# A change to a kernel

A Trainium2 kernel in raw Bass. Each change is traced through the code before it is run; then its result is given, and at the end why.

## The inputs

The reference program's inputs, by name, type and shape:

~~~text
x: float32 [2, 1024, 256]
ctx_1024: float32 [2, 77, 256]
fside_1x16xSxS2_0: float32 [1, 16, 1024, 77]
mask_BxS2_bk0: bool [2, 77]
g_xattn: float32 [4]
g_ffn: float32 [4]
L0_xattn_Wq: float32 [256, 256]
L0_xattn_bq: float32 [256]
L0_xattn_Wk: float32 [256, 256]
L0_xattn_bk: float32 [256]
L0_xattn_Wv: float32 [256, 256]
L0_xattn_bv: float32 [256]
L0_xattn_Wp: float32 [256, 256]
L0_xattn_bp: float32 [256]
L0_ffn_W_fc: float32 [1024, 256]
L0_ffn_b_fc: float32 [1024]
L0_ffn_A_fc: float32 [16, 256]
L0_ffn_B_fc: float32 [1024, 16]
L0_ffn_W_proj: float32 [256, 1024]
L0_ffn_b_proj: float32 [256]
L0_ffn_A_proj: float32 [16, 1024]
L0_ffn_B_proj: float32 [256, 16]
L1_xattn_W_a: float32 [256, 256]
L1_xattn_W_p: float32 [100, 256]
L1_xattn_V_p: float32 [1, 100]
L1_ffn_ln_g: float32 [256]
L1_ffn_ln_b: float32 [256]
L1_ffn_w_qkv_l: float32 [256, 1536]
L1_ffn_w_out_l: float32 [512, 256]
L1_ffn_null_q: float32 [256]
L1_ffn_rt_q: float32 [1, 256]
L1_ffn_rt_kv: float32 [1, 256]
L1_ffn_rms_g: float32 [256]
L1_ffn_w_q_h: float32 [256, 512]
L1_ffn_w_kv_h: float32 [256, 8, 128]
L1_ffn_null_kv: float32 [2, 8, 64]
L1_ffn_w_out_h: float32 [512, 256]
L2_xattn_w_sim: float32 [768]
L2_xattn_b_sim: float32 [1]
L2_xattn_W_qv: float32 [1024, 256]
L2_xattn_b_qv: float32 [256]
L2_ffn_wf: float32 [256, 256]
L2_ffn_uf: float32 [256, 256]
L2_ffn_bf: float32 [256]
L2_ffn_wi: float32 [256, 256]
L2_ffn_ui: float32 [256, 256]
L2_ffn_bi: float32 [256]
L2_ffn_wc: float32 [256, 256]
L2_ffn_uc: float32 [256, 256]
L2_ffn_bc: float32 [256]
L2_ffn_wo: float32 [256, 256]
L2_ffn_uo: float32 [256, 256]
L2_ffn_bo: float32 [256]
L2_ffn_in_c: float32 [256]
L3_xattn_q_w: float32 [256, 256]
L3_xattn_q_b: float32 [256]
L3_xattn_k_w: float32 [256, 256]
L3_xattn_k_b: float32 [256]
L3_xattn_v_w: float32 [256, 256]
L3_xattn_v_b: float32 [256]
L3_xattn_o_w: float32 [256, 256]
L3_xattn_o_b: float32 [256]
L3_ffn_gate_w: float32 [16, 256]
L3_ffn_w1: float32 [16, 256, 128]
L3_ffn_w3: float32 [16, 256, 128]
L3_ffn_w2: float32 [16, 128, 256]
~~~

## The kernel

This version passes the check below. Parts that the changes do not touch are left out, as marked.

~~~python
from contextlib import ExitStack
import numpy as np
import concourse.bass as bass
from concourse import mybir
F32 = mybir.dt.float32
BF16 = mybir.dt.bfloat16
U8 = mybir.dt.uint8
I32 = mybir.dt.int32
ALU = mybir.AluOpType
ACT = mybir.ActivationFunctionType
AX = mybir.AxisListType
P = 128
B, S, D = 2, 1024, 256
NT = B * S // P
HT = S // P
# ... lines 16 to 29 left out
HC = HDH // P
# ... lines 31 to 60 left out
        self.eng, self.sem, self.base, self.k, self.i, self.per = eng, sem, 0, 0, None, 0
    def link(self, ins):
        ins.then_inc(self.sem, 1)
        self.k += 1
        if self.i is None:
            self.eng.wait_ge(self.sem, self.base + self.k)
        else:
            self.eng.wait_ge(self.sem, self.i * self.per + (self.base + self.k))
# ... lines 69 to 111 left out
def done(layer, name):
    total = 0
    for each, count in TOTALS[name].items():
        if each == layer:
            return total
        total += count
def build(nc, ins, out):
    ctx = ExitStack()
    with ctx:
# ... lines 121 to 123 left out
        def sem(name):
            if name not in sems:
                sems[name] = ctx.enter_context(nc.semaphore(name))
            return sems[name]
        x = sb("x", [P, NT, D])
        hall = sb("hall", [P, NT, D])
        work = sb("work", [P, 9216])
        stats = sb("stats", [P, NT, 6])
        mean = sb("mean", [P, NT, 1])
# ... lines 133 to 186 left out
        hflat = hall[:, :, :].rearrange("p t d -> p (t d)")
# ... lines 188 to 195 left out
        def keep_busy(count, bank):
            for _ in range(count):
# ... lines 198 to 225 left out
        def mask_bias_sp(sp):
# ... lines 227 to 231 left out
            for n in range(HT):
                sp.wait_ge(sem("G_bias_free"), n + 1)
                sp.dma_start(masked_bias[n], BIAS_OUT).then_inc(sem("G_bias_out"), 16)
                if n + 1 < HT:
                    fetch(n + 1)
        def mask_bias_pool(pool):
            for n in range(HT):
                pool.wait_ge(sem("G_bias_in0"), 16 * (n + 1))
                if n:
                    pool.wait_ge(sem("G_bias_out"), 16 * n)
# ... lines 242 to 251 left out
        def heads16_pe(pe, L):
# ... lines 253 to 307 left out
            def scores(g):
# ... lines 309 to 319 left out
                for c in range(DC):
                    at = c * HPT * SC
                    for j in range(S_TILES):
                        rows = slice(j * HB32, (j + 1) * HB32)
# ... lines 324 to 420 left out
        def heads16_act(act, L):
            s = lambda n: sem(n if n in TOTALS else f"{L}_{n}")
            w = pk[L]
            def take_q(n, co):
                act.wait_ge(s("q_ps"), max(nth(n, 2, co), 2) + done(L, "q_ps"))
                nc.scalar.activation(A["qT"][:, n % 2, co, :], ps[:, Q_BANK, q_at(n, co):q_at(n, co) + D], ACT.Identity,
                                     bias=w["bq"][:, co:co + 1], scale=HD16 ** -0.5).then_inc(s("q_ready"), 1)
            def normed(n):
                for b in range(B):
                    t = n + b * HT
                    nc.scalar.activation(A["xn"][:, b, :], x[:, t, :], ACT.Identity, bias=A["nm"][:, t, :],
                                         scale=rstd[:, t, :]).then_inc(s("xn_ready"), 1)
# ... lines 433 to 435 left out
            def exps(k):
                p = weights_of(L, k)
                sub = A["sub"][:, k % 2, :].rearrange("p (h s) -> p h s", h=HPC)
                if L == "A":
                    act.wait_ge(s("sub_ready"), k + 1 + done(L, "sub_ready"))
                    nc.scalar.activation(A["em"][:, k % NU, :], A["mx"][:, k % 2, :], ACT.Exp,
                                         scale=-1.0).then_inc(s("em_ready"), 1)
                    nc.scalar.activation(p[:, :, 0:SC], sub, ACT.Exp).then_inc(s("em_ready"), 1)
                    act.wait_ge(s("em_ready"), 2 * k + 1)
                    nc.scalar.activation(p[:, :, SC], A["em"][:, k % NU, :], ACT.Copy, scale=0.0, bias=1.0).then_inc(s("p_ready"), 1)
# ... lines 446 to 451 left out
            def take_values():
                act.wait_ge(s("kv_ps"), 2 + done(L, "kv_ps"))
                for b in range(B):
# ... lines 455 to 457 left out
                    else:
                        a = nc.scalar.activation(vs, v, ACT.Copy, scale=keep[:, b:b + 1])
# ... lines 460 to 571 left out
        def heads16_dve(dve, L):
# ... lines 573 to 578 left out
            def normed(n):
                for b in range(B):
                    t = n + b * HT
                    ve.tensor_scalar(A["xn"][:, b, :], x[:, t, :], mean[:, t, :], rstd[:, t, :],
                                     ALU.subtract, ALU.mult).then_inc(s("xn_ready"), 1)
            def below(tiles):
                nm, mean_, rstd_ = (by_batch(v[:, :, 0])[:, :, tiles] for v in (A["nm"], mean, rstd))
# ... lines 586 to 679 left out
        FIRST, REST, WHOLE = slice(0, 2), slice(2, HT), slice(0, HT)
        B_EARLY, B_LATE = slice(0, HT - 1), slice(HT - 1, HT)
        def by_batch(v):
            return v.rearrange("p (b t) -> p b t", b=B)
        def first_stats(tiles):
            for b in range(B):
                for t in range(tiles.start, tiles.stop):
                    chain_dve.loose(nc.vector.bn_stats(stats[:, b * HT + t, :], x[:, b * HT + t, :]))
            chain_dve.settle()
        def norm_var_dve(dve, tiles):
            link, ve = chain_dve.link, nc.vector
            m0, m1, v0, v1 = (by_batch(stats[:, :, k])[:, :, tiles] for k in (1, 4, 2, 5))
            half, t1 = (by_batch(small[:, a:a + NT])[:, :, tiles] for a in (256, 272))
            mean_, rstd_ = (by_batch(v[:, :, 0])[:, :, tiles] for v in (mean, rstd))
# ... lines 694 to 700 left out
        def norm_std_dve(dve, L, tiles):
            rstd_ = by_batch(rstd[:, :, 0])[:, :, tiles]
            dve.wait_ge(sem("std"), 1 + done(L, "std"))
            chain_dve.link(nc.vector.reciprocal(rstd_, rstd_))
        def norm_dve(dve, L, tiles=WHOLE):
            norm_var_dve(dve, tiles)
            norm_std_dve(dve, L, tiles)
        def norm_act(act, L, tiles=WHOLE):
            rstd_ = by_batch(rstd[:, :, 0])[:, :, tiles]
# ... lines 710 to 721 left out
        def ffn_quant_pool(pool, q):
# ... lines 723 to 726 left out
            scale, inv, high, low = (small[:, c + k:c + k + 1] for c in (302, 306, 312, 314))
            if q == 0:
                pool.wait_ge(sem("B_inv"), 1)
            if step == 0:
                link(gp.tensor_scalar(d, w, inv, MAGIC, ALU.mult, ALU.add))
                link(gp.tensor_scalar(d, d, -MAGIC, scale, ALU.add, ALU.mult))
# ... lines 733 to 741 left out
        def ffn_scale_dve():
            link, ve = chain_dve.link, nc.vector
            scale, inv, high, low = (small[:, c:c + 2] for c in (302, 306, 312, 314))
            link(ve.tensor_scalar(scale, ABSMAX_ALL, 1.0 / 127.0, 0.0, ALU.mult, ALU.add))
            link(ve.reciprocal(inv, scale))
            link(ve.tensor_scalar(high, scale, 127.0, None, ALU.mult))
            ve.tensor_scalar(low, scale, -128.0, None, ALU.mult).then_inc(sem("B_inv"), 1)
# ... lines 749 to 760 left out
        def ffn_normed_dve(n):
            for b in range(B):
                t = n + b * HT
                nc.vector.tensor_scalar(BW["xn"][:, b, :], x[:, t, :], mean[:, t, :], rstd[:, t, :],
                                        ALU.subtract, ALU.mult).then_inc(sem("xn_ready"), 1)
        band = [slice(j * HB32, j * HB32 + RANK) for j in range(4)]
# ... lines 767 to 857 left out
        CG, CN = 2, HT // 2
        CT = B * CN
        CW = carve([("xn", (2, B, D)), ("xnT", (2, DC, B * P)), ("hidT", (B * P,)), ("keys", (DC, B * SC)), ("score", (CG, B, CN, SC)),
                    ("step", (CT, SC + 1)), ("count", (CT, SC)), ("e", (CG, CT, SC)), ("dist", (CG, CT, SC)), ("aT", (2, 4 * P)),
# ... lines 862 to 864 left out
        def local_normed_dve(n):
            for b in range(B):
                t = ctile(n, b)
                nc.vector.tensor_scalar(CW["xn"][:, n % 2, b, :], x[:, t, :], mean[:, t, :], rstd[:, t, :],
                                        ALU.subtract, ALU.mult).then_inc(sem("xn_ready"), 1)
        CW["waT"] = CW["aT"].rearrange("p a b -> p (a b)")[:, 0:DC * D].rearrange("p (c n) -> p c n", c=DC)
        def local_pe(pe):
# ... lines 872 to 878 left out
            def keys_ctx():
                pe.wait_ge(sem("C_keys_ready"), 1)
                for co in range(DC):
                    for qi in range(DC):
                        mm = nc.tensor.matmul(ps[:, 7, co * B * SC:(co + 1) * B * SC], CW["waT"][:, qi, co * P:(co + 1) * P],
                                              ctxT[:, qi, :], start=qi == 0, stop=qi == DC - 1)
                mm.then_inc(sem("s_ps"), 1)
            def turn_x(n):
                for b in range(B):
                    pe.wait_ge(sem("xn_ready"), n * B + b + 1 + done("C", "xn_ready"))
                    for c in range(DC):
                        mm = nc.tensor.transpose(ps[:, n % 2, c * D + b * P:c * D + (b + 1) * P],
                                                 CW["xn"][:, n % 2, b, c * P:(c + 1) * P], ident)
                mm.then_inc(sem("xT_ps"), 1)
            def project_x(n):
                pe.wait_ge(sem("xT_ready"), n + 1 + done("C", "xT_ready"))
                for c in range(DC):
                    mm = nc.tensor.matmul(ps[0:PSZ, 2, 0:B * P], w["wp"][:, c * PSZ:(c + 1) * PSZ], CW["xnT"][:, n % 2, c, :],
# ... lines 897 to 902 left out
                for b in range(B):
                    for c in range(DC):
                        mm = nc.tensor.matmul(ps[:, 3 + n % 2, b * SC:(b + 1) * SC], CW["xnT"][:, n % 2, c, b * P:(b + 1) * P],
                                              CW["keys"][:, c, n // CN * SC:(n // CN + 1) * SC], start=c == 0, stop=c == DC - 1)
                pe.wait_ge(sem("C_hid_ready"), n + 1)
                for b in range(B):
                    mm = nc.tensor.matmul(ps[:, 3 + n % 2, B * SC + b:B * SC + b + 1], CW["hidT"][0:PSZ, b * P:(b + 1) * P],
                                          w["vp"][0:PSZ, :], start=True, stop=True)
                mm.then_inc(sem("s_ps"), 1)
            def turn_a(g, r):
                for k in range(4):
                    mm = nc.tensor.transpose(ps[0:SC, (6, 2)[r], k * P:(k + 1) * P],
                                             CW["dist"][:, g, (k % B) * CN + 2 * r + k // B, :], ident)
                mm.then_inc(sem("aT_ps"), 1)
            def weigh(g, r):
# ... lines 918 to 920 left out
                for k in range(4):
                    nc.tensor.matmul(ps[:, C_Y_BANK[g][r][k // B], k % B * D:(k % B + 1) * D],
                                     CW["aT"][0:SC, r, k * P:(k + 1) * P], ctxN[:, g, :],
# ... lines 924 to 939 left out
        def local_act(act):
            def take_x(n):
                act.wait_ge(sem("xT_ps"), n + 1 + done("C", "xT_ps"))
                nc.scalar.copy(CW["xnT"][:, n % 2], ps[:, n % 2, :].rearrange("p (c n) -> p c n", c=DC)).then_inc(sem("xT_ready"), 1)
            act.wait_ge(sem("s_ps"), 1 + done("C", "s_ps"))
            nc.scalar.copy(CW["waT"], ps[:, 7, :].rearrange("p (c n) -> p c n", c=DC)).then_inc(sem("C_keys_ready"), 1)
            take_x(0)
            act.wait_ge(sem("s_ps"), 2 + done("C", "s_ps"))
            nc.scalar.copy(CW["keys"], ps[:, 7, 0:DC * B * SC].rearrange("p (c n) -> p c n", c=DC)).then_inc(sem("C_keys_ready"), 1)
            norm_act(act, "C1", B_LATE)
            def take_hidden(n):
                act.wait_ge(sem("C_hid_ps"), n + 1)
                nc.scalar.activation(CW["hidT"][0:PSZ, :], ps[0:PSZ, 2, 0:B * P], ACT.Tanh).then_inc(sem("C_hid_ready"), 1)
            def take_score(n):
                act.wait_ge(sem("s_ps"), n + 3 + done("C", "s_ps"))
                nc.scalar.copy(CW["score"][:, n // CN, :, n % CN, :],
                               ps[:, 3 + n % 2, 0:B * SC].rearrange("p (b s) -> p b s", b=B))
                nc.scalar.activation(CW["ez"][:, n // CN, :, n % CN], ps[:, 3 + n % 2, B * SC:B * SC + B], ACT.Exp,
                                     scale=-1.0).then_inc(sem("C_ez_ready"), 1)
            def gauss(g):
                act.wait_ge(sem("C_d2_ready"), g + 1)
                nc.scalar.activation(CW["dist"][:, g], CW["dist"][:, g], ACT.Square).then_inc(sem("C_gauss_ready"), 1)
                act.wait_ge(sem("C_gauss_ready"), 2 * g + 1)
                nc.scalar.activation(CW["dist"][:, g], CW["dist"][:, g], ACT.Exp, scale=-0.5).then_inc(sem("C_gauss_ready"), 1)
            def exps(g):
                act.wait_ge(sem("C_sc_ready"), g + 1)
                nc.scalar.activation(CW["e"][:, g], CW["e"][:, g], ACT.Exp).then_inc(sem("C_e_ready"), 1)
            def take_aT(g, r):
# ... lines 968 to 970 left out
                nc.scalar.copy(CW["aT"][0:SC, r, :], ps[0:SC, (6, 2)[r], :]).then_inc(sem("aT_ready"), 1)
# ... lines 972 to 982 left out
            def late(g):
                if g == 0:
                    gauss(1)
                elif g == 3:
                    exps(1)
                elif g == 5:
                    take_aT(1, 0)
                    take_aT(1, 1)
            return late
        def local_dve(dve):
            link, ve = chain_dve.link, nc.vector
            pos = CW["pos"]
            iota = pk["C"]["iota"].rearrange("p (o s) -> p o s", o=1).to_broadcast([P, CT, SC])
            edge = CW["edge"].rearrange("p (o s) -> p o s", o=1).to_broadcast([P, CT, SC + 1])
            over_s = lambda v, n=SC: v.rearrange("p (t o) -> p t o", o=1).to_broadcast([P, CT, n])
            dve.wait_ge(sem("C_in"), LOADS["C"])
            def counts(g):
                ez = CW["ez"][:, g].rearrange("p b n -> p (b n)")
# ... lines 1001 to 1003 left out
                link(ve.tensor_scalar(pos[:, 1, :], pos[:, 0, :], float(SC), None, ALU.mult))
                ve.tensor_tensor(CW["dist"][:, g], iota, over_s(pos[:, 1, :]), ALU.subtract).then_inc(sem("C_d2_ready"), 1)
                link(ve.tensor_scalar(pos[:, 2, :], pos[:, 1, :], MAGIC, None, ALU.add))
                link(ve.tensor_scalar(pos[:, 2, :], pos[:, 2, :], MAGIC, None, ALU.subtract))
                link(ve.tensor_tensor(pos[:, 3, :], pos[:, 2, :], pos[:, 1, :], ALU.is_gt))
                link(ve.tensor_tensor(pos[:, 2, :], pos[:, 2, :], pos[:, 3, :], ALU.subtract))
                link(ve.tensor_tensor(CW["step"], edge, over_s(pos[:, 2, :], SC + 1), ALU.subtract))
                link(ve.tensor_scalar(CW["step"], CW["step"], 0.0, float(WIN), ALU.max, ALU.min))
                link(ve.tensor_tensor(CW["count"], CW["step"][:, :, 1:SC + 1], CW["step"][:, :, 0:SC], ALU.subtract))
            def shifted(g):
                e = CW["e"][:, g]
                link(ve.tensor_scalar(e, CW["count"], 0.0, NEG, ALU.is_equal, ALU.mult))
# ... lines 1016 to 1025 stand in the diff
                e, rs = CW["e"][:, g], CW["rs"][:, g, :]
                link(ve.tensor_tensor(e, e, CW["count"], ALU.mult))
                link(ve.tensor_reduce(rs, e, AX.X, ALU.add))
                link(ve.reciprocal(rs, rs))
                link(ve.tensor_scalar(rs, rs, gates[:, 1:2], None, ALU.mult))
            def update(g, r, k):
                col = k % B * CN + 2 * r + k // B
                t = ctile(g * CN + 2 * r + k // B, k % B)
                if k % B == 0:
                    dve.wait_ge(sem("y_ps"), (2 * g + r) * 4 + k + B + done("C", "y_ps"))
                add = ve.scalar_tensor_tensor(out=x[:, t, :], in0=ps[:, C_Y_BANK[g][r][k // B], k % B * D:(k % B + 1) * D],
                                              scalar=CW["rs"][:, g, col:col + 1], in1=x[:, t, :], op0=ALU.mult, op1=ALU.add)
                if g == 0:
                    link(add)
                    ve.bn_stats(stats[:, t, :], x[:, t, :]).then_inc(sem("x_new"), 1)
                else:
                    add.then_inc(sem("x_new"), 1)
            link(ve.memset(CW["edge"][:, 0:1], NEG))
            link(ve.tensor_scalar(CW["edge"][:, 1:SC], pk["C"]["iota"][:, 0:SC - 1], 3.0, None, ALU.add))
            link(ve.memset(CW["edge"][:, SC:SC + 1], -NEG))
            for n in range(HT - 2):
                dve.wait_ge(sem("xT_ps"), n + 1 + done("C", "xT_ps"))
                local_normed_dve(n + 2)
# ... lines 1049 to 1064 stand in the diff
            return late
        EW = carve([("xn", (2, B, D)), ("hqT", (2, DC * B * P)), ("ehT", (2, DC * B * P)), ("aT", (3, B * P)), ("RT", (DC, B * SC)),
                    ("srow", (B * SC,)), ("sim", (HT, B, SC)), ("mx", (HT, B)), ("sum", (HT, B)), ("wgt", (B, HT)), ("wr", (B, HT)),
                    ("wrm", (B, HT)), ("m", (2, B)), ("c4", (2, B)), ("rs", (B,)), ("hcrow", (B * D,)), ("pick", (1,)), ("hc", (DC, B)),
                    ("w14", (B, DC, D)), ("tmp", (B, D)), ("cw", (B, D))])
        ET = hflat.rearrange("p (n c b t) -> p n c b t", n=HT, c=DC, b=B)
        EHALF = HT // 2
        HC_BANK, HC_COL_BANK, ROW_BANK, CW_BANK = 6, 7, 2, 3
        def sim_pe(pe):
# ... lines 1074 to 1221 left out
                nc.vector.tensor_scalar(EW["RT"][:, c, :], ctxT[:, c, :], w["w3"][:, c:c + 1], w["w1"][:, c:c + 1],
                                        ALU.mult, ALU.add).then_inc(sem("E_step"), 1)
        def sim_dve(dve):
# ... lines 1225 to 1232 left out
            def normed(n):
                if n >= 2:
                    dve.wait_ge(sem("xT_ps"), nth(n - 2, 1, 0) + done("E", "xT_ps"))
                for b in range(B):
                    t = n + b * HT
                    ve.tensor_scalar(EW["xn"][:, n % 2, b, :], x[:, t, :], mean[:, t, :], rstd[:, t, :],
# ... lines 1239 to 1289 left out
            link(ve.tensor_tensor(EW["wrm"], EW["wr"], by_t(mean), ALU.mult))
# ... lines 1291 to 1400 left out
        def rnn_act(act):
# ... lines 1402 to 1406 left out
            def gates_of(s, b):
                for g in range(3):
                    act.wait_ge(sem("F_z_ps"), s * 6 + b * 3 + g + 1)
                    for co in range(DC):
                        a = nc.scalar.activation(GW["gate"][:, b, g, co * FJ * P:(co + 1) * FJ * P],
                                                 ps[:, 1 + 3 * b + g, co * FJ * P:(co + 1) * FJ * P],
                                                 ACT.Tanh, bias=GW["bias"][:, b, g * DC + co:g * DC + co + 1],
                                                 scale=0.5 if g < 2 else 1.0)
# ... lines 1415 to 1428 left out
        def rnn_dve(dve):
# ... lines 1430 to 1441 left out
            def normed(s):
                if s:
                    dve.wait_ge(sem("xT_ps"), s * FJ + done("F", "xT_ps"))
                for j in range(FJ):
                    for b in range(B):
                        t = s * FJ + j + b * HT
                        ve.tensor_scalar(GW["xn"][:, j, b, :], x[:, t, :], mean[:, t, :], rstd[:, t, :],
# ... lines 1449 to 1493 left out
        RT = carve([("s", (NG, HT)), ("u", (NG, HT)), ("sc", (NG, HT)), ("pos", (NG, HT)), ("one", (NG, HT)), ("sel", (NG, HT)),
                    ("mark_pad", (2 * NG, PAD + HT)), ("cum0", (2 * NG, PAD + HT)), ("cum1", (2 * NG, PAD + HT)), ("pre", (2 * NG, HT)),
                    ("k", (NG,)), ("left", (NG,)), ("found", (NG, 2)),
                    ("ssq", (NT,)), ("scale", (NT,)), ("oneq", (NT,)), ("unsel", (NT,)),
                    ("flow", (P,)), ("group", (NR,)), ("turned", (NR,)), ("which", (NG,)), ("col", (6,)),
                    ("above", (NR,)), ("need", (1,)), ("count", (1,)), ("rung", (1,)), ("pair", (2,)), ("bits", (2,)), ("field", (6,))], route)
# ... lines 1500 to 1508 left out
        LW = carve([("qT", (HC, S)), ("p", (2, 4, 2 * P)), ("pT", (2, 8 * P)), ("oT", (HC, P)), ("nm", (2, 4)), ("sum", (2, 4)),
# ... lines 1510 to 1514 left out
        LW["junk"] = LW["p"].rearrange("p (j c) h n -> p j c (h n)", c=1)[:, :, 0, 0:2 * D].rearrange("p j (k n) -> p j k n", k=2)
# ... lines 1516 to 1523 left out
        DEV = small[:, 400:400 + 3 * NT].rearrange("p (k n) -> p k n", k=3)
# ... lines 1525 to 1538 left out
        GATHERED = [hall[:, b * NSLOT // P:(b + 1) * NSLOT // P, :] for b in range(B)]
# ... lines 1540 to 1545 left out
        LN2 = float(np.log(2.0))
# ... lines 1547 to 1550 left out
        QK_BANK = [1, 2, 3, 4, 7, 0]
# ... lines 1552 to 1555 left out
        def light_dve(dve, local_late):
# ... lines 1557 to 1559 left out
            def deviations(b):
                tiles = slice(b * HT, (b + 1) * HT)
                m0, m1, v0, v1 = (stats[:, tiles, k] for k in (1, 4, 2, 5))
                half, var, mean_ = small[:, 256:256 + NT][:, tiles], small[:, 272:272 + NT][:, tiles], mean[:, tiles, 0]
# ... lines 1564 to 1569 left out
                link(ve.tensor_scalar(DEV[:, 0, tiles], var, EPS, None, ALU.add))
                link(ve.tensor_scalar(DEV[:, 1, tiles], var, 1.0 + EPS, EPS * EPS, ALU.mult, ALU.add))
                ve.tensor_scalar(DEV[:, 2, tiles], var, float(D), None, ALU.mult).then_inc(sem("var"), 1)
                dve.wait_ge(sem("std"), b + 1 + done("D", "std"))
                link(ve.reciprocal(DEV[:, 0:2, tiles], DEV[:, 0:2, tiles]))
            sT, eT, flow = LW["sT"][0:NR], LW["eT"][0:NR], RT["flow"][0:NR]
            group, turned, which = RT["group"][0:NR], RT["turned"][0:NR], RT["which"][0:NR]
            m, c, th, part, ln, kv = (RT["col"][0:NR, j:j + 1] for j in range(6))
            level = sT[:, P:P + 1]
            power, fraction = (SHARE_BITS[0:NR, j:j + 1] for j in range(2))
            keff = [min(k * FETCH, SEQ_CAP) for k in (NQ, NKV)]
            def normed(n):
                if n % HT >= 2:
                    dve.wait_ge(sem("xT_ps"), n - 1 + done("D", "xT_ps"))
                ve.tensor_scalar(light_xn(n), x[:, n, :], mean[:, n, :], DEV[:, 1, n:n + 1],
# ... lines 1585 to 1592 stand in the diff
                        ve.scalar_tensor_tensor(out=LW["junk"][:, t % 2, k, :], in0=x[:, t, :], scalar=mean[:, t, :], in1=r[rt],
                                                op0=ALU.subtract, op1=ALU.mult,
                                                accum_out=s_cols[:, t + k * NT, :]).then_inc(sem("D_h_read"), 1)
            def row_scales():
# ... lines 1597 to 1608 stand in the diff
                link(ve.tensor_scalar(RT["oneq"], flat32(RT["one"])[:, 0:NT], gates[:, 5:6], None, ALU.mult))
                link(ve.memset(RT["mark_pad"], 0.0))
            def route_setup():
                level0 = [float(np.log(np.float32(S)) - np.log(np.float32(k))) for k in keff]
                for rr, k in enumerate((NQ, NKV)):
                    link(ve.memset(RT["k"][:, rr * B:(rr + 1) * B], float(k)))
                link(ve.tensor_reduce(which, ident[0:NR, 0:NR].rearrange("p (g t) -> p g t", g=NG), AX.X, ALU.add))
                wide = which.rearrange("p (g o) -> p g o", o=1).to_broadcast([NR, NG, HT])
                half = group.rearrange("p (g t) -> p g t", g=NG)
# ... lines 1618 to 1637 left out
            def rounds(first, count):
                for k in range(first, first + count):
# ... lines 1640 to 1658 left out
            def search_setup():
                link(ve.tensor_reduce(lane, pk["const"]["before"], AX.X, ALU.add))
                link(ve.tensor_scalar(lane, lane, -1.0, float(P - 1), ALU.mult, ALU.add))
# ... lines 1662 to 1667 left out
                link(ve.memset(RT["need"][0:B * QUAD], float(NQ)))
                link(ve.memset(RT["need"][B * QUAD:P], float(NKV)))
                link(ve.memset(low, 0.0))
                link(ve.tensor_copy(cand, RT["field"][:, 0:1]))
            def search(r):
# ... lines 1673 to 1675 left out
                link(ve.tensor_scalar(COUNTED, SCORES, cand, 0.0, ALU.is_ge, ALU.add, accum_out=RT["count"]))
                link(ve.transpose(turned_, RT["count"].to_broadcast([P, NR])))
                link(ve.scalar_tensor_tensor(out=RT["group"], in0=turned_, scalar=RT["need"], in1=RT["above"], op0=ALU.is_ge, op1=ALU.mult,
                                             accum_out=step))
                link(ve.tensor_scalar(RT["pair"][:, 0:1].bitcast(I32), step, float(2 ** (SEARCH_BITS - (r + 1) * SEARCH_STEP)), None, ALU.mult))
# ... lines 1681 to 1720 left out
            def token_pairs():
                link(ve.tensor_copy(slots16, pk["const"]["slots"]))
                link(ve.tensor_scalar(token16[:, :, 0], pk["const"]["slots"][:, 0:NT], float(P), lane, ALU.mult, ALU.add))
# ... lines 1724 to 1730 left out
            def take_columns(b):
# ... lines 1732 to 1736 left out
                for h in range(2):
                    ve.tensor_scalar(tokens[:, b, h, :], pairs[:, KC:, 0], -float(b * S + h * 512), None, ALU.add).then_inc(sem("D_slots"), 1)
# ... lines 1739 to 1767 left out
            def row_max(n, u):
                dve.wait_ge(sem("s_ps"), nth(n, 2, u) + done("D", "s_ps"))
                ve.tensor_reduce(LW["nm"][:, u, :], ps[:, 1 + 2 * u:3 + 2 * u, :].rearrange("p k (h s) -> p (k h) s", h=2),
                                 AX.X, ALU.max, negate=True).then_inc(sem("D_nm_ready"), 1)
            def weigh_sum(n, u):
                dve.wait_ge(sem("p_ready"), nth(n, 2, u) + done("D", "p_ready"))
                ve.reciprocal(LW["rs"][:, u, :], LW["sum"][:, u, :]).then_inc(sem("rs_ready"), 1)
# ... lines 1775 to 1814 left out
                if more:
                    row_max(n + 1, 1)
                between(b, i, 1)
            for b in range(B):
                if b == 0:
                    dve.wait_ge(sem("x_new"), HT + done("C", "x_new"))
                    deviations(0)
                    for i in range(HT):
# ... lines 1823 to 1836 stand in the diff
                    for i in range(HT // 2, SPELLS):
                        spell_start(i)
                        rounds(i * SPELL, SPELL)
                    final_scores()
                    search_setup()
                blocked_windows(b)
                for j in range(NV // 2):
                    take_v(b, j)
                row_max(b * HT, 0)
# ... lines 1846 to 1865 left out
        def light_act(act, local_late):
            w = pk["D"]
            eT, sT = LW["eT"][0:NR], LW["sT"][0:NR]
# ... lines 1869 to 1875 left out
            def take_x(n):
# ... lines 1877 to 1880 left out
                for lo, hi, at in spans:
                    for c in range(DC):
                        a = nc.scalar.activation(LB["xnT"][:, c, at:at + hi - lo], light_xT_ps(n)[:, c * P + lo:c * P + hi],
                                                 ACT.Identity, scale=w["lng"][:, c:c + 1], bias=w["lnb"][:, c:c + 1])
                a.then_inc(sem("xT_ready"), 1)
            def take_qk(b, g):
                act.wait_ge(sem("D_k_ps"), nth(b, NQK, g))
                bank = QK_BANK[g % len(QK_BANK)]
                if g < len(QGROUPS):
                    c, half = QGROUPS[g]
                    a = nc.scalar.activation(LW["qT"][:, c, half * 512:(half + 1) * 512], ps[:, bank, :], ACT.Copy, scale=DH ** -0.5)
# ... lines 1892 to 1895 left out
            def take_pT(n, u):
                act.wait_ge(sem("pT_ps"), nth(n, 2, u) + done("D", "pT_ps"))
                nc.scalar.copy(LW["pT"][:, u, :].rearrange("p (k n) -> p k n", k=2), ps[:, 5:7, :]).then_inc(sem("pT_ready"), 1)
            def exps(n, u):
                act.wait_ge(sem("D_nm_ready"), nth(n, 2, u))
                for h in range(4):
                    a = nc.scalar.activation(LW["p"][:, u, h, :], ps[:, 1 + 2 * u + h % 2, h // 2 * D:(h // 2 + 1) * D],
                                             ACT.Exp, bias=LW["nm"][:, u, h % 2 * 2 + h // 2:h % 2 * 2 + h // 2 + 1],
                                             accum_out=LW["sum"][:, u, h:h + 1])
                a.then_inc(sem("p_ready"), 1)
            def take_o(n, u):
                act.wait_ge(sem("o_ps"), nth(n, 2, u) + done("D", "o_ps"))
                nc.scalar.copy(LW["oT"][:, 2 * u:2 * u + 2, :].rearrange("p c n -> p (c n)"),
# ... lines 1909 to 1925 left out
            def take_deviations(b):
                tiles = slice(b * HT, (b + 1) * HT)
                act.wait_ge(sem("var"), b + 1 + done("D", "var"))
                nc.scalar.activation(DEV[:, :, tiles], DEV[:, :, tiles], ACT.Sqrt).then_inc(sem("std"), 1)
            take_deviations(0)
            for b in range(B):
                if b == 0:
                    for i in range(HT):
                        take_x(i)
                for g in range(NQK):
# ... lines 1936 to 1942 stand in the diff
                            route_exp(HT // 2 + g // 4)
                        else:
                            route_ln()
                            act.wait_ge(sem("D_y_shift"), SPELLS + 1)
                            nc.scalar.activation(eT[:, 0:P], eT[:, 0:P], ACT.Exp).then_inc(sem("D_sc"), 1)
                exps(b * HT, 0)
                for i in range(HT):
                    tile(b, i)
        def light_pool(pool):
            def share(n, u):
                pool.wait_ge(sem("rs_ready"), nth(n, 2, u) + done("D", "rs_ready"))
                for half in range(2):
                    heads = slice(2 * half, 2 * half + 2)
                    nc.gpsimd.tensor_tensor(LW["p"][:, u, heads, :], LW["p"][:, u, heads, :],
                                            LW["rs"][:, u, heads].rearrange("p (h o) -> p h o", o=1).to_broadcast([P, 2, 2 * P]),
# ... lines 1958 to 1978 left out
        def light_pe(pe, local_late):
# ... lines 1980 to 1990 left out
            def project_qk(b, g):
                if g == 0:
                    pe.wait_ge(sem("xT_ready"), b * HT + HT + done("D", "xT_ready"))
                if b and g == QK_BANK.index(0):
                    pe.wait_ge(sem("D_x_light"), b * HT)
                if b == 0 and QK_BANK[g % len(QK_BANK)] in (3, 7) and g >= len(QK_BANK):
                    pe.wait_ge(sem("x_new"), (HT + 4 if QK_BANK[g % len(QK_BANK)] == 3 else NT) + done("C", "x_new"))
                if g >= len(QK_BANK):
                    pe.wait_ge(sem("D_k_ready"), nth(b, NQK, g - len(QK_BANK)))
                bank = QK_BANK[g % len(QK_BANK)]
# ... lines 2001 to 2019 left out
            def scores(b, i, u):
                n = b * HT + i
                for pos in range(2):
# ... lines 2023 to 2026 left out
                    for wnd in range(2):
# ... lines 2028 to 2032 left out
                        for k in range(2):
                            hd, half = 4 * u + 2 * pos + k, slice(k * DH, (k + 1) * DH)
                            mm = nc.tensor.matmul(ps[wnd * WINDOW:(wnd + 1) * WINDOW, 1 + 2 * u + k, pos * D + lo:pos * D + hi],
                                                  LW["qT"][half, hd // 2, i * P + wnd * WINDOW:i * P + (wnd + 1) * WINDOW],
# ... lines 2037 to 2039 left out
            def turn_p(n, u):
                if n or u:
                    pe.wait_ge(sem("pT_ready"), nth(n, 2, u) - 1 + done("D", "pT_ready"))
                for h in range(4):
                    if h % 2 == 0:
                        pe.wait_ge(sem("pn_ready"), nth(n, 4, 2 * u + h // 2) + done("D", "pn_ready"))
                    for k in range(2):
                        m = 2 * h + k
                        mm = nc.tensor.transpose(ps[:, 5 + m // 4, m % 4 * P:(m % 4 + 1) * P],
                                                 LW["p"][:, u, h, k * P:(k + 1) * P], ident)
                mm.then_inc(sem("pT_ps"), 1)
            def weigh_v(n, i, u):
# ... lines 2052 to 2054 left out
                for pair in range(2):
                    for k in range(2):
                        for j in range(2):
                            h = 2 * pair + j
                            hd = 4 * u + h
                            mm = nc.tensor.matmul(ps[j * DH:(j + 1) * DH, 7, u * D + pair * P:u * D + (pair + 1) * P],
                                                  LB["v"][:, (i + k) % HT, hd * DH:(hd + 1) * DH],
                                                  LW["pT"][:, u, (2 * h + k) * P:(2 * h + k + 1) * P], start=k == 0, stop=k == 1,
                                                  skip_group_check=True)
                mm.then_inc(sem("o_ps"), 1)
            def project(n):
# ... lines 2066 to 2076 left out
                for c in range(HC):
                    if c % 2 == 0:
                        pe.wait_ge(sem("on_ready"), nth(n, 2, c // 2) + done("D", "on_ready"))
                    mm = nc.tensor.matmul(ps[:, 0, 0:D], LW["oT"][:, c, :], w["wout"][:, c * D:(c + 1) * D],
# ... lines 2081 to 2119 left out
            for b in range(B):
# ... lines 2121 to 2123 left out
                for g in range(NQK):
                    if b == 0 and g == len(QK_BANK):
                        pe.wait_ge(sem("D_k_ready"), len(QK_BANK))
                        local_late()
                    project_qk(b, g)
                if b == 0:
                    pe.wait_ge(sem("D_h_read"), 2 * NT + 1)
# ... lines 2131 to 2137 left out
                    project_v(b, j)
                pe.wait_ge(sem("D_v_ready"), nth(b, NV, NV // 2))
                if b == 1:
                    pe.wait_ge(sem("D_sc"), 1)
                    nc.tensor.transpose(ps[:, 0, 0:NR], LW["eT"][0:NR, 0:P], ident[0:NR, 0:NR]).then_inc(sem("D_sT_ps"), 1)
                pe.wait_ge(sem("D_v_ready"), nth(b, NV, NV - 1))
                for i in range(HT):
                    tile(b, i)
                weigh_v(b * HT + HT - 1, HT - 1, 1)
# ... lines 2147 to 2155 stand in the diff
            sp.wait_ge(sem("D_scaled"), NT)
            sp.dma_start(hall_rows.rearrange("(t p) d -> p t d", p=P), hall[:, :, :]).then_inc(sem("rows_out"), 16)
            sp.wait_ge(sem("D_sc"), 1)
            sp.dma_start(score_rows, LW["eT"][0:NR, 0:P]).then_inc(sem("rows_out"), 16)
            sp.wait_ge(sem("rows_out"), 32)
            for g in range(NG):
                sp.dma_start(SCORES[g * QUAD:(g + 1) * QUAD, :],
                             score_rows[g * HT:(g + 1) * HT].rearrange("r n -> (r n)").partition_broadcast(QUAD)).then_inc(sem("D_row"), 16)
# ... lines 2164 to 2244 left out
        def heavy_act(act):
            w = pk["D"]
            def take_keys_in(b):
                act.wait_ge(sem("D_gather_ps"), 2 * b + 1)
                for c in range(DC):
                    nc.scalar.activation(HB["xkT"][:, c, :], ps[:, c, :], ACT.Copy,
                                         scale=w["rmsg"][:, c:c + 1]).then_inc(sem("D_gT"), 1)
            def take_queries_in(b):
                act.wait_ge(sem("D_gather_ps"), 2 * b + 2)
                for c in range(DC):
                    nc.scalar.activation(HB["xqT"][:, c, :], ps[:, 2, c * NQ:(c + 1) * NQ], ACT.Copy,
                                         scale=w["rmsg"][:, c:c + 1]).then_inc(sem("D_gT"), 1)
# ... lines 2257 to 2259 left out
            def take_q(b):
                for j in range(2):
                    act.wait_ge(sem("D_qh_ps"), nth(b, 2, j))
                    nc.scalar.activation(HWK["qT"][:, 2 * j:2 * j + 2, :], ps[:, 4 + j, :].rearrange("p (c n) -> p c n", c=2), ACT.Copy,
                                         scale=DH ** -0.5).then_inc(sem("D_qh"), 1)
# ... lines 2265 to 2298 left out
        def heavy_pe(pe):
# ... lines 2300 to 2349 left out
            def scores(b, u):
                qc, c = HUNITS[u]
                for j in range(2):
                    half = slice(j * DH, (j + 1) * DH)
# ... lines 2354 to 2469 left out
        FIRST_T = NT // 2
        NJT = (B * S * TOP + NE * (P - 1)) // P
# ... lines 2472 to 2583 left out
        def moe_act(act):
            act.wait_ge(sem("H_step"), 1)
            for t in range(NT):
                nc.scalar.activation(hall[:, t, :], x[:, t, :], ACT.Identity, bias=MW["nm"][:, t:t + 1],
                                     scale=rstd[:, t, :]).then_inc(sem("xn_ready"), 1)
            act.wait_ge(sem("H_step"), 3)
            nc.scalar.activation(MW["pr"], MW["pr"], ACT.Exp)
            for t in range(NT):
# ... lines 2592 to 2594 left out
                nc.scalar.activation(HOT_HI[:, t % NHOT], HOT_AT[:, t % NHOT], ACT.Copy, scale=MW["id"][:, t:t + 1]
# ... lines 2596 to 2610 left out
        def moe_dve(dve):
# ... lines 2612 to 2615 left out
            link(ve.tensor_tensor(MW["mcs"], per_t(mean[:, :, 0]), per_e(COLSUM), ALU.mult))
            link(ve.tensor_reduce(MW["pcol"], pk["const"]["before"], AX.X, ALU.add))
            link(ve.tensor_scalar(MW["pcol"], MW["pcol"], -1.0, float(P - 1), ALU.mult, ALU.add))
            link(ve.tensor_scalar(MW["id"], slots[:, 0:NT], float(P), MW["pcol"], ALU.mult, ALU.add))
            norm_std_dve(dve, "H", WHOLE)
            ve.scalar_tensor_tensor(out=MW["nm"], in0=mean[:, :, 0], scalar=-1.0, in1=rstd[:, :, 0], op0=ALU.mult,
# ... lines 2622 to 2636 left out
            link(ve.scalar_tensor_tensor(out=eq, in0=cum, scalar=float(TOP), in1=eq, op0=ALU.is_le, op1=ALU.mult))
# ... lines 2638 to 2655 left out
            early, late = slice(0, FIRST_T), slice(FIRST_T, NT)
            loose(ve.tensor_tensor(jump, off[:, NE:2 * NE], end[:, 0:NE], ALU.subtract))
            link(ve.scalar_tensor_tensor(out=eq[:, late], in0=ranks[:, late], scalar=1.0 / P, in1=half(ce[:, 0:NE]), op0=ALU.mult, op1=ALU.is_ge))
            link(ve.tensor_tensor(eq[:, late], eq[:, late], half(jump), ALU.mult))
            link(ve.tensor_tensor(eq[:, late], eq[:, late], half(off[:, 0:NE]), ALU.add))
            loose(ve.scalar_tensor_tensor(out=MW["slot"][:, late], in0=eq[:, late], scalar=float(P), in1=ranks[:, late], op0=ALU.mult, op1=ALU.add))
            link(ve.scalar_tensor_tensor(out=MW["slot"][:, early], in0=half(off[:, 0:NE]), scalar=float(P), in1=ranks[:, early], op0=ALU.mult, op1=ALU.add))
            link(ve.scalar_tensor_tensor(out=MW["slot"], in0=MW["slot"], scalar=1.0, in1=MSEL, op0=ALU.add, op1=ALU.mult))
            def tile_experts():
# ... lines 2665 to 2667 left out
                link(ve.scalar_tensor_tensor(out=MW["ej"], in0=past[:, NE - 1:NE], scalar=-float(NE), in1=MW["ej"], op0=ALU.mult, op1=ALU.add))
                ve.tensor_scalar(MW["ej"], MW["ej"], float(NE - 1), float(EWID), ALU.min, ALU.mult).then_inc(sem("H_step"), 1)
# ... lines 2670 to 2677 left out
            link(ve.scalar_tensor_tensor(out=lo16, in0=hi16, scalar=-float(P), in1=u4, op0=ALU.mult, op1=ALU.add))
# ... lines 2679 to 2692 left out
            def product(j):
# ... lines 2694 to 2736 left out
            product(0)
            for j in range(NJT):
                if j + 1 < NJT:
                    product(j + 1)
# ... lines 2741 to 2765 left out
        def moe_pool(pool):
# ... lines 2767 to 2776 left out
            def back(t, k):
                tiles = 2 * ((NJ1 + 1) // 2) if t < FIRST_T else NJT
                if t >= NBB and k == 0:
                    pool.wait_ge(sem("x_new"), t - NBB + 1 + done("H", "x_new"))
                gp.indirect_dma_start(out=BACK_BUF[:, t % NBB * TOP + k, :], out_offset=None, in_=expert_rows[0:tiles * P, :],
# ... lines 2782 to 2797 left out
        def moe_sp(sp):
            out_v = out.rearrange("b (t p) d -> p (b t) d", p=P)
            for b in range(B):
                sp.wait_ge(sem("xn_ready"), (b + 1) * HT + done("H", "xn_ready"))
                sp.dma_start(hall_rows.rearrange("(t p) d -> p t d", p=P)[:, b * HT:(b + 1) * HT], hall[:, b * HT:(b + 1) * HT, :]
# ... lines 2803 to 2815 left out
        def _(sp):
            def load_x(tiles, name):
                for b in range(B):
                    sp.dma_start(x[:, b * HT + tiles.start:b * HT + tiles.stop, :],
                                 ins["x"][b, tiles.start * P:tiles.stop * P, :].rearrange("(t p) d -> p t d", p=P)).then_inc(sem(name), 16)
# ... lines 2821 to 2856 left out
            sp.wait_ge(sem("G_bias_out"), 16 * HT)
# ... lines 2858 to 2872 left out
        def _(act):
# ... lines 2874 to 2878 left out
            local_late = local_act(act)
            light_act(act, local_late)
# ... lines 2881 to 2890 left out
        def _(pe):
            heads16_pe(pe, "A")
            ffn_pe(pe)
            local_late = local_pe(pe)
            light_pe(pe, local_late)
# ... lines 2896 to 2901 left out
        def _(dve):
            nonlocal chain_dve
            chain_dve = Chain(dve, sem("dve_chain"))
# ... lines 2905 to 2914 left out
            local_late = local_dve(dve)
            light_dve(dve, local_late)
# ... lines 2917 to 2997 left out
~~~

## The check

Each version is built for the chip and then run in the instruction-level simulator with its race detector on. The run must end, and the outputs must be finite and agree with the reference within bounds. A version can fail by a data race, a semaphore race, a deadlock, NaN or inf, wrong values, a read of memory that it has not written, or a refusal by the build. The simulator fills memory that was never written with NaN and refuses most reads of bytes that still belong to an earlier tile.

## Change 1, to the kernel above

~~~diff
--- before.py
+++ after.py
@@ -1016,10 +1016,11 @@
                 link(ve.tensor_tensor(e, e, CW["score"][:, g].rearrange("p b n s -> p (b n) s"), ALU.add))
                 link(ve.tensor_reduce(pos[:, 4, :], e, AX.X, ALU.max))
                 ve.tensor_tensor(e, e, over_s(pos[:, 4, :]), ALU.subtract).then_inc(sem("C_sc_ready"), 1)
+            def counted(g):
+                dve.wait_ge(sem("C_gauss_ready"), 2 * (g + 1))
+                link(ve.tensor_tensor(CW["dist"][:, g], CW["dist"][:, g], CW["count"], ALU.mult))
             def weights(g):
                 e, a = CW["e"][:, g], CW["dist"][:, g]
-                dve.wait_ge(sem("C_gauss_ready"), 2 * (g + 1))
-                link(ve.tensor_tensor(a, a, CW["count"], ALU.mult))
                 dve.wait_ge(sem("C_e_ready"), g + 1)
                 ve.tensor_tensor(a, a, e, ALU.mult).then_inc(sem("a_ready"), 1)
             def row_scale(g):
@@ -1049,16 +1050,21 @@
                 if n == 4:
                     counts(0)
             shifted(0)
+            counted(0)
             weights(0)
             row_scale(0)
             for r in range(2):
                 for k in range(4):
                     update(0, r, k)
-            def late():
+            def late(token_scores):
                 counts(1)
                 shifted(1)
+                token_scores(slice(0, 4))
+                counted(1)
+                token_scores(slice(4, 6))
                 weights(1)
                 row_scale(1)
+                token_scores(slice(6, HT))
                 for r in range(2):
                     for k in range(4):
                         update(1, r, k)
@@ -1585,8 +1591,8 @@
                                  ALU.subtract, ALU.mult).then_inc(sem("xn_ready"), 1)
             def blocked_row():
                 link(ve.memset(negrow, NEG))
-            def token_scores():
-                for t in range(NT):
+            def token_scores(tiles):
+                for t in range(tiles.start, tiles.stop):
                     if t >= 2:
                         dve.wait_ge(sem("D_h_read"), 2 * (t - 1))
                     for k, rt in enumerate(("rtq", "rtkv")):
@@ -1597,12 +1603,14 @@
                 dve.wait_ge(sem("D_h_read"), 2 * NT)
                 s = RT["s"].rearrange("p (k b) t -> p k (b t)", k=2)
                 ve.tensor_tensor(s, s, DEV[:, 0:1, :].to_broadcast([P, 2, NT]), ALU.mult).then_inc(sem("D_h_read"), 1)
-                norm = RT["ssq"]
-                link(ve.tensor_tensor(norm, DEV[:, 2, :], DEV[:, 0, :], ALU.mult))
+            def value_scales(b):
+                tiles = slice(b * HT, (b + 1) * HT)
+                norm = RT["ssq"][:, tiles]
+                link(ve.tensor_tensor(norm, DEV[:, 2, tiles], DEV[:, 0, tiles], ALU.mult))
                 link(ve.tensor_scalar(norm, norm, 1e-12, None, ALU.max))
                 link(ve.reciprocal(norm, norm))
-                link(ve.tensor_tensor(norm, norm, DEV[:, 0, :], ALU.mult))
-                ve.tensor_scalar(RT["scale"], norm, float(D) ** 0.5, None, ALU.mult).then_inc(sem("D_scale"), 1)
+                link(ve.tensor_tensor(norm, norm, DEV[:, 0, tiles], ALU.mult))
+                ve.tensor_scalar(RT["scale"][:, tiles], norm, float(D) ** 0.5, None, ALU.mult).then_inc(sem("D_scale"), 1)
             def selected_ones():
                 link(ve.tensor_scalar(RT["one"], RT["sc"], -1.0, 1.0, ALU.mult, ALU.add))
                 link(ve.tensor_tensor(RT["one"], RT["one"], RT["sc"], ALU.add))
@@ -1823,14 +1831,16 @@
                         normed(i)
                         if i == 1:
                             blocked_row()
-                    local_late()
+                    value_scales(0)
+                    local_late(token_scores)
                     chain_dve.settle()
                     dve.wait_ge(sem("x_new"), NT + done("C", "x_new"))
                     for t in range(HT, NT):
                         chain_dve.loose(ve.bn_stats(stats[:, t, :], x[:, t, :]))
                     chain_dve.settle()
                     deviations(1)
-                    token_scores()
+                    value_scales(1)
+                    token_scores(slice(HT, NT))
                     row_scales()
                     route_setup()
                 else:
@@ -1936,7 +1946,7 @@
                     take_qk(b, g)
                     if b == 0:
                         local_late(g)
-                        if g == len(QK_BANK) - 1:
+                        if g == len(QK_BANK) + 1:
                             take_deviations(1)
                     if b == 1 and g % 4 == 1:
                         if HT // 2 + g // 4 < SPELLS:
@@ -2147,9 +2157,10 @@
                 project(b * HT + HT - 1)
         def route_pool(pool):
             gp = nc.gpsimd
-            pool.wait_ge(sem("D_scale"), 1)
             pool.wait_ge(sem("G_bias_out"), 16 * HT)
             for n in range(NT):
+                if n % HT == 0:
+                    pool.wait_ge(sem("D_scale"), n // HT + 1)
                 gp.tensor_scalar(hall[:, n, :], x[:, n, :], mean[:, n, :], RT["scale"][:, n:n + 1], ALU.subtract, ALU.mult
                                  ).then_inc(sem("D_scaled"), 1)
         def route_sp(sp):
~~~

### Trace

1. Hunks in order.
 - `weights(g)` loses its `C_gauss_ready` wait and the product `dist*count`. Both go to `counted(g)`.
 - The order becomes `counted(0)`, `weights(0)`. `late` takes `token_scores` and interleaves slices 0:4, 4:6 and 6:8.
 - `token_scores(tiles)` loops over a range. It touches `LW["junk"]`, `s_cols` and `D_h_read`.
 - `row_scales` gives its norm chain to `value_scales(b)`. It touches `RT["ssq"]`, `RT["scale"]`, `DEV` and `D_scale`, which now gets two increments.
 - DVE calls `value_scales(0)` before `local_late`, then `value_scales(1)` and `token_scores(slice(HT, NT))` after `deviations(1)`.
 - ACT moves `take_deviations(1)` from g = 5 to g = 7.
 - `route_pool` waits `D_scale` 1 at n = 0 and 2 at n = 8, then writes `hall`.

2. Group products. For g = 1, `counted(1)` waits `C_gauss_ready` 4. ACT's `gauss(1)` supplies increments 3 and 4 after `C_d2_ready` 2, which `counts(1)` issues earlier on DVE. `CW["count"]` was completed through `link`. The product is linked, so `weights(1)` reads a finished `dist`. It then waits `C_e_ready` 2 from `exps(1)`, fed by `C_sc_ready` 2 out of `shifted(1)`. For g = 0 the emitted order is the old one exactly. The waits travel with their reads.

3. Tiles read early. Are x tiles 0 to 7 final before `token_scores(slice(0, 4))`? `update(0, r, k)` has two r and four k, eight updates, each followed by `bn_stats(...).then_inc(sem("x_new"), 1)`. `deviations(0)` begins after `x_new` reaches HT = 8 in this phase and reads stats 0 to 7. The late part then makes stats for `range(HT, NT)`. So group 0 is tiles 0 to 7 and group 1 is tiles 8 to 15. `update(1, ...)` writes no tile that the early scores or the early pool work reads. `mean` for tiles 0 to 7 comes from `deviations(0)`, and `normed(i)` already reads it before `local_late`. That answers yes.

4. `D_h_read` counts. Tile 0 gives 1, 2 and tile 1 gives 3, 4. Tile 2 waits 2, which frees junk slot 0. Tile 4, after `counted(1)`, waits 6. Tile 6 waits 10. Tile 8, after `deviations(1)`, waits 14, so tile 6's use of slot 0 is complete. Tile 15 waits 28. The total is 32, `row_scales` waits 2 * NT = 32 and makes 33, and PE waits 2 * NT + 1 = 33. Each tile appears in exactly one slice: 0:4, 4:6, 6:8, 8:16. All increments come from DVE in order.

5. `value_scales(0)`. It reads `DEV[:, 2, 0:8]`, written by ACT's Sqrt and covered by the wait on `std` 1 in `deviations(0)`, and `DEV[:, 0, 0:8]`, whose reciprocal is linked. Its own intermediates are linked through `norm`. The last op writes `RT["scale"][:, 0:8]` and raises `D_scale` to 1. `value_scales(1)` uses columns 8 to 15 after `std` 2 and raises it to 2. No column is written while the pool may read it. The pool's n = 0..7 read columns 0..7 after 1, and n = 8..15 read 8..15 after 2. With n = 8 the wait is 8 // 8 + 1 = 2. No increment from another engine is printed, so neither wait can be met by the wrong event.

6. Does `row_scales` still find its inputs? It multiplies all of `RT["s"]` by `DEV[:, 0:1, :]`. Both halves of `DEV` row 0 are linked reciprocals by then, and the 32 accumulations are waited. Removing the norm chain removes only ops on `ssq` and `scale`. Its links waited on `dve_chain`, not on `D_h_read`, so no explicit wait for `s` was lost.

7. ACT's move: can it close a cycle? PE runs g = 0..5, waits `D_k_ready` 6, runs its late local work, then g = 6 (bank 1) and g = 7 (bank 2). The `x_new` waits apply to banks 3 and 7 only, so g = 8 is the first such group, waiting HT + 4. ACT delivers g = 0..5 with `gauss(1)` at 0, `exps(1)` at 3 and both `take_aT` at 5. These need DVE's `counts(1)`, `shifted(1)` and `weights(1)`, and the inserted token scores wait only on DVE's own counter. ACT then takes groups 6 and 7, which need no DVE deviation result, and serves `var` 2. DVE reaches `deviations(1)` after updates that need PE's local work, already before g = 6. PE's g = 8 needs only updates that precede `deviations(1)` on DVE. PE's wait for 33 comes after all groups. The graph has no cycle. NQK itself is on a left-out line, but the printed bank 3 and 7 condition for g >= 6 is meaningful only with groups at 8 and above.

8. ACT's Sqrt on `DEV[:, :, 8:16]` against early DVE reads: `value_scales(0)` touches only 0:8 and token scores read no `DEV`. The columns are disjoint.

9. Early pool writes to `hall[:, 0:8]`. They now overlap the end of the local phase. The pool still waits `G_bias_out` 16 * HT. Printed local code uses `CW`, `x`, `ctxT`, `ctxN`, `pk` and `stats`, none of them shown in `hall`. `xnT`, `v` and `qT` of the light phase coexist with hall writes in the old order too: the pool could start right after `row_scales`, while `project_v` still ran. Whether `hall` backs some local operand is decided by left-out lines, and the printed ones show no conflict. GpSimd reading and writing SBUF is legal: the operands are not in PSUM.

10. Early writes to `LW["junk"]` and `RT`. Could they lie over live `CW` data? ACT writes `LW["qT"]` at g = 0 before `gauss(1)`, so at least the first piece of `LW` already coexists with the late local work. `junk` is in the adjacent `LW["p"]`. `RT` is carved with its own argument `route`. The bases are on left-out lines, so this is the residual risk. The router weights `r[rt]` are read earlier too, and their load wait is also unprinted. No printed line makes either a fault.

11. Hardware legality. `value_scales` uses slices of fp32 SBUF tiles with matching [P, 8] shapes, and token score operands are unchanged. The Trainium skill page "VectorE: DVE Perf Modes" warns that DRAIN does not protect a same-engine read after write. Each new dependent pair here has a link or semaphore wait, except across ops with no shared bytes.

12. Weighing. Semaphore totals, tile partition and the three-engine wait graph all close. The riskiest new access is the pool's early read of `RT["scale"][:, n:n + 1]` with its write to `hall`. The read is closed by `pool.wait_ge(sem("D_scale"), n // HT + 1)`, and aliasing of `hall`, `LW["p"]` and `RT` stays an open doubt. The forecast is that the version passes.

Verdict before the run: it passes the check (chance of passing: 77 in 100).

### Result

The version failed with a data race.

~~~text
RaceCondition: Single-core race (core 0)
READ(work) without proper synchronization with prior op WRITE(work) which is DVE instruction #414, but this READ is only synchronized with DVE instructions through #412.
Prior Instruction I-11533 : DVE TensorScalarPtr out=[dt.float32@work_set+4352:[[9216, 128], [1, 256]], dt.float32@route_set+18:[[900, 128], [1, 1]]] in=[dt.float32@x_set+512:[[4096, 128], [1, 256]], dt.float32@mean_set+2:[[16, 128], [1, 1]], dt.float32@rows_D_set+256:[[1280, 128], [1, 256]]] op0=AluOpType.subtract reverse0=False op1=AluOpType.mult reverse1=False apply_transpose=False is_tensor_scalar_addr=False is_scalar_tensor_tensor=True is_tensor_tensor_scan=False negate_second_output=False  update:S[D_h_read]++1
Current Instruction I-11538 : DVE TensorTensor wait:S[C_gauss_ready]>=4 out=[dt.float32@work_set+6932:[[9216, 128], [1, 616]]] in=[dt.float32@work_set+6932:[[9216, 128], [1, 616]], dt.float32@work_set+4468:[[9216, 128], [1, 616]]] op=AluOpType.mult  update:S[dve_chain]++1
~~~

## Trying a fix

Write #414 is tile 2's `k` = 1 `junk` output, `work` 4352 to 4607; the read is `counted(1)`, operands 6932 and 4468, 616 floats each. From 616 = 8 * 77, the carve puts `count` at 4468 to 5083 and `e[:, 0]` at 5084 to 5699. `junk` slot 0 is 4096 to 4607, slot 1 likely 5120 to 5631. Tile 3 waits 4, covering tile 1 only, hence #412. A wait alone would leave 140 floats per partition of `count` overwritten, which `counted(1)` and `row_scale(1)` read. The early `token_scores(slice(0, 4))` set this off; slice 4:6 repeats it before `row_scale(1)`. A repair that keeps the early scores before `row_scale(1)` needs junk space off `count`. Slot 1 lies in `e[:, 0]`, dead after `row_scale(0)`; using one slot needs each tile to wait for its predecessor.

~~~diff
--- before.py
+++ after.py
@@ -1594,8 +1594,8 @@
             def token_scores(tiles):
                 for t in range(tiles.start, tiles.stop):
-                    if t >= 2:
-                        dve.wait_ge(sem("D_h_read"), 2 * (t - 1))
+                    if t:
+                        dve.wait_ge(sem("D_h_read"), 2 * t)
                     for k, rt in enumerate(("rtq", "rtkv")):
-                        ve.scalar_tensor_tensor(out=LW["junk"][:, t % 2, k, :], in0=x[:, t, :], scalar=mean[:, t, :], in1=r[rt],
+                        ve.scalar_tensor_tensor(out=LW["junk"][:, 1, k, :], in0=x[:, t, :], scalar=mean[:, t, :], in1=r[rt],
                                                 op0=ALU.subtract, op1=ALU.mult,
                                                 accum_out=s_cols[:, t + k * NT, :]).then_inc(sem("D_h_read"), 1)
~~~

All junk now stays inside the dead first half of `e`, below `e[:, 1]` at 5700, so `count` survives through `row_scale(1)`. Waiting 2 * t covers both writes of the preceding tile before the slot is reused; the total remains 32, then 33. The wait cannot deadlock, because DVE has already issued those increments. The main remaining risk is the pool's early write of `hall`, whose possible aliases stand on left-out lines and which the first fault may have hidden. Chance of passing: 81 in 100.

The patched version passed the check.

The run confirms that moving the products off `count` removes the fault, with no second one behind it; the patched version was not run on a chip. It cures the overlap. Given up is slot alternation, for tiles 8 to 15 too, which could keep `t % 2`; inside one slice each wait before reuse is needed in one slot. "covering tile 1 only" is false: a count of 4 covers tiles 0 and 1. Slot 1's place, given above as likely, follows from the message's offset for slot 0 and the printed `("p", (2, 4, 2 * P))`: 4096 + 1024 is 5120.

## Why change 1 failed

The rule reported is the message's: a read needs synchronization with the prior write, even on one engine. Before the change, `token_scores()` ran after `local_late()`, so `count` had no reader left. A chip would be harmed (not run): the code destroys live counts in program order. The Trainium skill page "VectorE: DVE Perf Modes" adds that DRAIN does not order a same-engine read after write; the overwrite is the sure harm.

The trace in hindsight. Step 10 went wrong. It asked whether `LW["junk"]` could lie over live `CW` data, then left it as "residual risk" and inferred safety from ACT writing `LW["qT"]`. A neighbouring buffer's use proves nothing about `CW["count"]`.

The ends of both `carve` calls are on left-out lines, but the message's offsets put both layouts in `work`, counted from 0. The `CW` list puts `count` at 2304 + 4·SC + 16·SC + 8·(SC + 1). Even without the message's SC, `count` spans 2312 + 28·SC to 2312 + 36·SC. That meets a junk slot for every SC from 50 to 118. `LW["oT"][:, 2 * u:2 * u + 2, :]` implies HC = 4, so `qT` ends at 4096 and both slots follow. The same sum shows `e[:, 0]` under slot 1, which the patched version uses.

Step 2 called `count` complete through `link` without looking for a later writer. Step 4 counted correctly but did not note that only 4 increments were known at `counted(1)`. Step 11 was false in saying that each new dependent pair has a wait except across ops with no shared bytes. Step 12 therefore ranked the wrong access as riskiest.

To carry over. When work is moved ahead of a stage's last reads, add up both carved layouts over the shared buffer and compare each moved write, scratch outputs included, with every operand still to be read. Then check that each read has a wait for the earlier writes to its bytes, those of its own engine included.
